# A change to a kernel

A Trainium2 kernel in raw Bass. Each change is traced through the code before it is run; then its result is given, and at the end why.

## The inputs

From the reference program:

~~~python
kernel_name = 'mk_gnn_ffn_d1_gnn_r32_6d5f16'
~~~

The reference program's inputs, by name, type and shape:

~~~text
x: float32 [3125, 256]
src: int32 [53125]
dst: int32 [53125]
L0_gnn_W1: float32 [256, 256]
L0_gnn_a1_src: float32 [4, 64]
L0_gnn_a1_dst: float32 [4, 64]
L0_gnn_b1: float32 [256]
L0_gnn_ln_g: float32 [256]
L0_gnn_ln_b: float32 [256]
L0_gnn_W2: float32 [256, 256]
L0_gnn_a2_src: float32 [1, 256]
L0_gnn_a2_dst: float32 [1, 256]
L0_gnn_b2: float32 [256]
L0_ffn_Wr: float32 [256, 8]
L0_ffn_br: float32 [8]
L0_ffn_ln_g: float32 [8, 256]
L0_ffn_ln_b: float32 [8, 256]
L0_ffn_W1: float32 [8, 256, 1024]
L0_ffn_b1: float32 [8, 1024]
L0_ffn_W2: float32 [8, 1024, 256]
L0_ffn_b2: float32 [8, 256]
~~~

## The kernel

This version passes the check below. Parts that the changes do not touch are left out, as marked.

~~~python
import numpy as np
import concourse.bass as bass
from concourse import mybir
from contextlib import ExitStack
P = 128
N, D = 3125, 256
HEADS, CH = 4, 64
E_IN = 53125
LOOPS = 625
EXPERTS, HID = 8, 1024
SLOPE, EPS = 0.2, 1e-5
NT = (N + P - 1) // P
# ... lines 13 to 21 left out
NW = (N + WIN - 1) // WIN
# ... lines 23 to 30 left out
W1T = HEADS * (CH + 1)
# ... lines 32 to 36 left out
NE, ND = 13, 14
EW, DW = NE * PER_TILE, ND * PER_TILE
CB = ((0, 1),) + tuple((t, min(3, ND - t)) for t in range(1, ND, 3))
B1 = CB[:1 + NE // 3]
B2 = tuple((t, min(2, ND - t)) for t in range(0, ND, 2))
Q1, Q2 = len(B1) * NT, len(B2) * NT
# ... lines 43 to 47 left out
PAIRS, PAIRS2 = (NW - EW) // 2, (NW - DW) // 2
SKIP = PAIRS - PAIRS2
EDGE_TILES = range(ND, NT)
# ... lines 51 to 66 left out
XCHUNKS = (0, 6, 12, 18, NT)
# ... lines 68 to 71 left out
assert PAIRS2 % 2 == 0 and LOOP_ROWS <= NE and (NW - EW) % 2 == 0 and B1[-1][0] + B1[-1][1] == NE
# ... lines 73 to 75 left out
def visits_of(b):
    t0, k = CB[b]
    return [(w, v) for t in range(t0, t0 + k) for w in windows_of(t) for v in range(VISITS)]
FIRST_VISITS = visits_of(0)
N_FIRST = len(FIRST_VISITS)
VISITS_AT = {}
_u = N_FIRST
for _b in range(1, len(CB)):
    for _n, (_w, _v) in enumerate(visits_of(_b)):
        VISITS_AT.setdefault((_b - 1) * NT + _n // PER_STEP, []).append((_w, _v, _u))
        _u += 1
def last_pair(t):
    return min((t - NE + 1) * PER_TILE // 2, PAIRS) - 1
# ... lines 89 to 95 stand in the diff
        table.setdefault(q, []).append(n)
    return table
PAIR1_AT, PAIR2_AT = at_step(PAIR1), at_step(PAIR2)
USES = [("window", w) for t in range(B1[0][0], B1[0][0] + B1[0][1]) for w in windows_of(t)]
for _q in range(Q1):
    USES += [("window", w) for w, v, u in VISITS_AT.get(_q, ()) if v == 0]
# ... lines 102 to 117 stand in the diff
        g.refine = g.root + 1
    groups.sort(key=lambda g: g.refine)
    taken = [q for g in groups for q in g.spread]
    last = 0
    for g in groups:
        g.turn = []
        for i in range(len(g.tiles)):
            q = max(last + 2, g.refine + 1)
            while any(a - 2 < q < a + 3 for a in taken):
                q += 1
            g.turn.append(q)
            last = q
    return groups
def plan2():
    groups = [Group(range(t0, t0 + k), True, NT * (j + 1)) for j, (t0, k) in enumerate(B2)]
    groups += [Group([t], False, PAIR2[last_pair2(t)] + 2) for t in EDGE_TILES]
    groups.sort(key=lambda g: g.end)
    last = turn = 0
    for g in groups:
        g.copy = []
        for i in range(len(g.tiles)):
            last = max(last + 1, g.end + 1 + 2 * i)
# ... lines 140 to 142 left out
        for i in range(len(g.tiles)):
            turn = max(turn + 4, g.norm[-1] + 4)
            g.turn.append(turn)
    return groups
G1, G2 = plan1(), plan2()
def edge_row(t):
    return 3 + (t - NE) % 2
for _t in range(NE, NT - 2):
    _g, _h = (next(g for g in G1 if t in g.tiles) for t in (_t, _t + 2))
    assert _g.turn[_g.tiles.index(_t)] - 1 < _h.norm[_h.tiles.index(_t + 2)]
for _b in range(len(B1) - 1):
    _g, _h = (next(g for g in G1 if B1[b][0] in g.tiles) for b in (_b, _b + 1))
    assert max(_g.turn) - 1 < min(_h.norm)
ORDER1 = [t for g in G1 for t in g.tiles]
ORDER2 = [t for g in G2 for t in g.tiles]
E1 = {t: e for e, t in enumerate(ORDER1)}
E2 = {t: e for e, t in enumerate(ORDER2)}
ROOT1 = {id(g): n for n, g in enumerate(sorted(G1, key=lambda g: g.root))}
END1 = max(g.turn[-1] for g in G1) + 8
END2 = max(g.turn[-1] for g in G2) + 8
def tiles_at(groups, what, q, late=0):
    return [(g, i, t) for g in groups for i, t in enumerate(g.tiles) if i < len(what(g)) and what(g)[i] + late == q]
SPREADS_BEFORE, TURNS_BEFORE = {}, {}
_a = _b = 0
for _q in range(END1):
    for _g, _i, _t in tiles_at(G1, lambda g: g.spread, _q):
        SPREADS_BEFORE["spread", _t], TURNS_BEFORE["spread", _t] = _a, _b
# ... lines 170 to 173 left out
EDGE_ROWS_AT = [1 + 20 * _k for _k in range((len(EDGE_TILES) + 3) // 4)]
ROWS_AT = {_q: f"edge{_k}" for _k, _q in enumerate(EDGE_ROWS_AT)}
for _j in range(1, len(B2)):
    ROWS_AT[(_j - 1) * NT + 9] = _j
ROWS_OF, LOGITS_BEFORE, ROWS_BEFORE = {}, {}, {}
_a, _b = B1[0][1] + 1, 0
for _q in range(END2):
    if _q in ROWS_AT:
        ROWS_OF[_q], LOGITS_BEFORE["rows", _q] = _a, _b
# ... lines 183 to 186 left out
VB2 = [B1[0][1]] + [ROWS_OF[(j - 1) * NT + 9] for j in range(1, len(B2))]
def build(nc, x, src, dst, g_w1, g_a1s, g_a1d, g_b1, g_lng, g_lnb, g_w2, g_a2s, g_a2d, g_b2,
# ... lines 189 to 204 left out
    with ExitStack() as ctx:
# ... lines 206 to 223 left out
        orow = sb("orow", [P, 5, D])
        xr = orow[:, 2:4, :]
# ... lines 226 to 238 left out
        vb0 = sb("vb0", [P, B1[0][1], HEADS, P])
# ... lines 240 to 246 left out
        p2 = sb("p2", [P, NT, 1])
        pu2 = sb("pu2", [P, NT, 1])
        np2 = sb("np2", [P, NT, 1])
        v2 = sb("v2", [P, NT, 1])
# ... lines 251 to 268 left out
        ident = sb("ident", [P, P])
# ... lines 270 to 276 left out
        iota_r = [iota_k] + [sb(f"iota_r{k}", [P, NT * (hi - lo)], f16) for k, (lo, hi) in enumerate(REACH) if k]
# ... lines 278 to 326 left out
        C1 = [arena_u[:, (b % 2) * 9600:(b % 2) * 9600 + NT * k * P].rearrange("p (h n) -> p h n", h=NT) for b, (_, k) in enumerate(CB)]
# ... lines 328 to 354 left out
        vb2 = [vbb[:, k * 256:(k + 1) * 256] for k in range(2)]
        ve2 = vbb[:, 512:512 + len(EDGE_TILES) * P]
        vT = F2[0:NT * HEADS, 0:P]
        Wg = ring_a[:, 0:NT * P].rearrange("p (s n) -> p s n", s=NT)
        OT = spare[:, 0:HEADS * 384].rearrange("p (h n) -> p h n", h=HEADS)
# ... lines 360 to 370 left out
        gb_u = orow[:, 0, 0:KEYS // 2].bitcast(u16).rearrange("p (h d) -> p h d", d=WIN)
# ... lines 372 to 380 left out
        edB = orow[:, 1, 0:P]
        diag = orow[:, 1, P:2 * P]
# ... lines 383 to 388 left out
        bank = [ctx.enter_context(nc.psum_tensor(f"bank{k}", [P, 512], f32)) for k in range(8)]
# ... lines 390 to 414 left out
        s_H = sem("tile_projected")
        s_HS = sem("projection_in_sbuf")
        s_HE = sem("scores_in_sbuf")
# ... lines 418 to 424 left out
        s_ex = sem("weights_ready")
        s_fl = sem("flags_ready")
        s_vt = sem("v_table_ready")
# ... lines 428 to 438 left out
        s_vb = sem("v_rows_spread")
        s_vbs = sem("v_rows_in_sbuf")
# ... lines 441 to 460 left out
        s_on = sem("sums_normalised")
# ... lines 462 to 508 left out
        class Chain:
            def __init__(self, eng, sem_):
                self.eng, self.sem, self.n, self.i = eng, sem_, 0, None
            def link(self, ins):
                self.n += 1
                ins.then_inc(self.sem, 1)
                at = self.n if self.i is None else self.i * self.per + (self.n - self.first * self.per)
                self.eng.wait_ge(self.sem, at)
# ... lines 517 to 522 left out
        def slanted(a, at, dims):
            return bass.AP(a.tensor, a.offset + at, [list(a.ap[0])] + dims)
# ... lines 525 to 540 left out
        def block_of(t):
            return next(b for b, (t0, k) in enumerate(CB) if t0 <= t < t0 + k)
        def tiles1(b):
            return range(CB[b][0], CB[b][0] + CB[b][1])
        def bank_of(use):
            return bank[4 + USE_OF[use] % 2]
        def spread_of(g):
            return g.spread
# ... lines 549 to 554 left out
        def slice_of(g):
            return slice(g.tiles[0], g.tiles[-1] + 1)
        block = ctx.enter_context(nc.Block())
        @block.sync
        def _(sp):
# ... lines 560 to 568 left out
            sp.dma_start(gen.rearrange("(t p) c -> p t c", p=P), h2f[:, 0:W1T].unsqueeze(1).broadcast_to([P, NT, W1T])).then_inc(s_gz, 16)
# ... lines 570 to 575 left out
            def block_rows(b):
                t0, k = B1[b]
                if b > 1:
                    sp.wait_ge(s_r, b * NT)
                sp.dma_start(vb1[:, 0:k, :, :].rearrange("p t h n -> p (t h n)"),
                             v_rows[t0:t0 + k].rearrange("t h n -> (t h n)").unsqueeze(0).partition_broadcast(P)).then_inc(s_vl, 16)
# ... lines 582 to 586 left out
            def store_counts(b):
                for i, t in enumerate(tiles1(b)):
# ... lines 589 to 592 left out
            def load_counts(j):
                t0, k = B2[j]
                for i in range(k):
                    sp.dma_start(C2[j % 2][:, i, :, :], c_all[0, t0 + i]).then_inc(s_cld[j % 2], 16)
# ... lines 597 to 605 left out
            for q in range(END1):
                if q % NT == 0 and 1 < q // NT < len(B1):
                    block_rows(q // NT)
                if q % NT == 1 and 0 < q // NT < len(CB):
                    store_counts(q // NT)
                for g, i, t in tiles_at(G1, norm_of, q, -6):
                    if g.dense:
                        after(sp, s_on, t - 1)
# ... lines 614 to 620 left out
                if q == Q1 + 2:
                    for par in range(2):
                        sp.wait_ge(s_cst[par], 16 * sum(CB[b][1] for b in range(par, len(CB), 2)))
# ... lines 624 to 627 left out
                for g, i, t in tiles_at(G1, turn_of, q, 6):
                    sp.wait_ge(s_HS, NT + E1[t] + 1)
                    sp.wait_ge(s_HE, NT + E1[t] + 1)
# ... lines 631 to 633 left out
            for q in range(END2):
                for g, i, t in tiles_at(G2, copy_of, q, -6):
                    e = E2[t]
                    rows = slice(0, P if t < NT - 1 else LAST)
                    after(sp, s_on, NE + e - 1)
                    sp.dma_start(XB[:, e % 2, 1, :], gen[t * P:(t + 1) * P, :]).then_inc(s_gl2[e % 2], 16)
                    sp.dma_start(xr[rows, e % 2, :], x[t * P:t * P + rows.stop, :]).then_inc(s_xl[e % 2], 16)
                if q % NT == 0 and 0 < q // NT < len(B2) - 1:
# ... lines 642 to 665 left out
        def _(pool):
            pool.memset(ident[:, :], 0.0).then_inc(s_pool, 1)
# ... lines 668 to 672 left out
            pool.affine_select(out=ident[:, :], in_=ident[:, :], compare_op=ALU.not_equal, fill=1.0,
# ... lines 674 to 713 left out
            for par in range(2):
                pool.wait_ge(s_cst[par], 16 * sum(CB[b][1] for b in range(par, len(CB), 2)))
# ... lines 716 to 723 left out
            for n in range(PAIRS + ROW_SLOTS[1], PAIRS + PAIRS2):
# ... lines 725 to 755 left out
        def _(act):
            act.dma_start(w1a[:, :, 0:D], g_w1.rearrange("(k p) n -> p k n", p=P)).then_inc(s_w, 16)
            for k, a in enumerate((g_a1s, g_a1d)):
                act.dma_start(a12[:, 0, k, :], a.rearrange("h c -> (h c)").unsqueeze(0).partition_broadcast(P)).then_inc(s_w, 16)
            act.dma_start(w2a[:, :, 0:D], g_w2.rearrange("(k p) n -> p k n", p=P)).then_inc(s_w, 16)
            for k, a in enumerate((g_a2s, g_a2d)):
# ... lines 762 to 776 left out
            def root_of(tiles, n):
                act.wait_ge(s_var, n)
                act.activation(root[:, tiles], vpe[:, tiles], ACT.Sqrt).then_inc(s_root, 1)
            def window_out(w):
                t = w // PER_TILE
                b = block_of(t)
                act.wait_ge(s_vis, (w + 1) * VISITS)
                if b >= 2 and w == CB[b][0] * PER_TILE:
                    act.wait_ge(s_a, (b - 1) * NT)
                    act.wait_ge(s_cst[b % 2], 16 * sum(CB[a][1] for a in range(b % 2, b - 1, 2)))
                i, wi = t - CB[b][0], w % PER_TILE
                act.activation(C1[b][:, :, i * P + wi * WIN:i * P + (wi + 1) * WIN],
                               bank_of(("window", w))[:, 0:KEYS].rearrange("p (h d) -> p h d", d=WIN), ACT.Copy).then_inc(s_cw, 1)
            def keys_out(g):
# ... lines 791 to 793 left out
                if g == 0:
                    act.activation(lo_s[:, :, :], a, ACT.Copy)
                    act.activation(kk_s[:, :, :].rearrange("p v w -> p w v"), b, ACT.Copy).then_inc(s_lk, 1)
                else:
                    act.activation(idx_e[:, :].rearrange("p (w v) -> p w v", v=PAIR), a, ACT.Copy)
                    act.activation(dst_e[:, :].rearrange("p (w v) -> p w v", v=PAIR), b, ACT.Copy).then_inc(s_lk, 1)
# ... lines 800 to 804 left out
            for n in range(NT + 2):
                if n in (3, 6):
                    chunk_root(n // 3 + 1)
                if n < NT:
                    act.wait_ge(s_T, n + 1)
                    after(act, s_H, n - 3)
                    act.activation(xnT[:, n % 4, :, :], bank[(2, 6)[n % 2]][:, 0:D].rearrange("p (k n) -> p k n", k=2), ACT.Copy).then_inc(s_TS, 1)
                if n == 12:
                    keys_out(0)
                if n >= 2:
                    t = n - 2
                    act.wait_ge(s_H, t + 1)
                    act.activation(sd1[:, :, t, :], bank[(3, 7)[t % 2]][:, D:D + 2 * HEADS].rearrange("p (k h) -> p k h", k=2), ACT.Copy).then_inc(s_HE, 1)
                    act.activation(slots[:, t, 0:W1T].rearrange("p (h c) -> p h c", c=CH + 1)[:, :, 0:CH],
                                   bank[(3, 7)[t % 2]][:, 0:D].rearrange("p (h c) -> p h c", c=CH), ACT.Copy).then_inc(s_HS, 1)
                if n >= 14:
                    while VISITS * (done + 1) <= 2 * (n - 13) and done < N_FIRST // VISITS:
                        window_out(done)
                        done += 1
            while done < N_FIRST // VISITS:
                window_out(done)
                done += 1
            def weights(layer, p, second, v, esm, edm, power):
                act.wait_ge(s_em, layer + 1)
# ... lines 829 to 834 stand in the diff
                        act.dma_start((src_g[1], dst_g[1])[k], a[0:ROWS, :].rearrange("r c -> (r c)").rearrange("(p j) -> p j", p=P)).then_inc(s_ge_in[1], 16)
                    act.dma_start(glx[:, k * 8:k * 8 + LOOP_ROWS], a[ROWS:ROWS + LOOP_ROWS, :].rearrange("r p -> p r"),
                                  allow_slow_non_contiguous=True).then_inc(s_ge_in[layer], 16)
                act.sem_inc(s_gc[layer], 1)
                with act.Fori(0, NT) as t:
                    with act.Fori(0, PER_TILE) as wi:
                        w = t * PER_TILE + wi
                        act.wait_ge(s_gv[layer], w * GBATCH + GBATCH)
                        act.activation(gb_u, bank[4][:, 0:KEYS].rearrange("p (h d) -> p h d", d=WIN), ACT.Copy).then_inc(s_gc[layer], 1)
                        act.wait_ge(s_gc[layer], w + 2)
                        act.dma_start(c_all[1, ds(t, 1), :, :, ds(wi * WIN, WIN)].rearrange("o p h d -> p (o h) d"), gb_u).then_inc(s_ge_in[layer], 16)
                        act.wait_ge(s_ge_in[layer], w * 16 + (48 + 32 * layer))
            def general_layer(layer, heads, width):
                with act.Fori(0, NT) as t:
# ... lines 849 to 857 left out
                    act.activation(XB[:, 0, 0, 0:width], bank[1][:, 0:width], ACT.Copy).then_inc(s_gxs[layer], 1)
# ... lines 859 to 862 left out
            for t in range(B1[0][1]):
                act.wait_ge(s_vb, t + 1)
                act.activation(vb0[:, t, :, :], bank[7][:, :].rearrange("p (h n) -> p h n", h=HEADS), ACT.Copy).then_inc(s_vbs, 1)
# ... lines 866 to 872 left out
            def sums_out(b):
                n = B1[b][1] * P
                after(act, s_tr, B1[b][0])
                for h in range(HEADS):
                    act.wait_ge(s_mm, ((b + 1) * NT - 1) * HEADS + h + 1)
                    act.activation(OT[0:CH + 1, h, 0:n], bank[h][0:CH + 1, 0:n], ACT.Copy).then_inc(s_ot, 1)
            def pair_out(p):
# ... lines 880 to 884 left out
                for h in range(HEADS):
                    ins = act.activation(XE[2 * WIN * k:2 * WIN * (k + 1), i, 0, h * (CH + 1):(h + 1) * (CH + 1)],
                                         bank_of(("pair", p))[2 * WIN * h:2 * WIN * (h + 1), h * (CH + 1):(h + 1) * (CH + 1)], ACT.Copy)
                ins.then_inc(s_qd, 1)
            def hooks1(q):
                for g, i, t in tiles_at(G1, copy_of, q):
                    if g.dense:
                        act.wait_ge(s_tr, t + 1)
                        after(act, s_on, t - 1)
                        act.activation(XB[:, t % 2, 0, :], bank[6][:, 0:W1T], ACT.Copy).then_inc(s_xb, 1)
                for g in G1:
                    if g.root == q:
                        root_of(slice_of(g), 4 + ROOT1[id(g)] + 1)
                for g, i, t in tiles_at(G1, turn_of, q, 2):
                    e = E1[t]
                    act.wait_ge(s_T, NT + e + 1)
                    after(act, s_H, NT + e - 3)
                    for k in range(2):
                        ins = act.activation(xnT[:, e % 4, k, :], bank[6][:, k * P:(k + 1) * P], ACT.Relu,
                                             scale=cols[:, 96 + k:97 + k], bias=cols[:, 98 + k:99 + k])
# ... lines 905 to 911 stand in the diff
            act.wait_ge(s_vbs, B1[0][1])
            q = 0
            for b, (t0, k) in enumerate(B1):
                if b:
                    act.wait_ge(s_vl, 16 * b)
                for s in range(NT):
                    after(act, s_mm, (q - SLOTS1 + 1) * HEADS)
                    for h in range(HEADS):
                        ins = act.activation(S1[q % SLOTS1][:, h * k * P:(h + 1) * k * P].rearrange("p (t n) -> p t n", n=P),
                                             (vb1 if b else vb0)[:, 0:k, h, :], ACT.Copy, scale=u1[:, s, h:h + 1])
# ... lines 922 to 929 left out
                    if q == 8:
                        keys_out(1)
                    hooks1(q)
                    q += 1
            sums_out(len(B1) - 1)
            while q < END1:
                for w, v, u in VISITS_AT.get(q - 2, ()):
                    if v == VISITS - 1:
                        window_out(w)
                for p in PAIR1_AT.get(q - 2, ()):
# ... lines 940 to 953 stand in the diff
                    after(act, s_on, NE + e - 1)
                    if g.dense:
                        j = t // 2
                        act.wait_ge(s_mm, Q1 * HEADS + (j + 1) * NT)
                        sums = bank[(j % 2) * 2 + t % 2]
                    else:
                        act.wait_ge(s_pv, visited(PAIRS + last_pair2(t), PAIR - 1))
                        sums = bank[4 + t % 2]
                    act.activation(XB[:, e % 2, 0, 0:W2T], sums[:, 0:W2T], ACT.Copy).then_inc(s_xb, 1)
                for g, i, t in tiles_at(G2, turn_of, q):
                    e = E2[t]
# ... lines 965 to 980 stand in the diff
                act.wait_ge(s_in, there)
# ... lines 982 to 988 stand in the diff
                    k = B2[j][1]
                    if s == 0:
                        act.wait_ge(s_vbs, VB2[j] + 1)
                    after(act, s_mm, (Q1 * HEADS + m - SLOTS2 + 1) if m >= SLOTS2 else 0)
                    act.activation(S2[m % SLOTS2][:, 0:k * P], vb2[j % 2][:, 0:k * P], ACT.Relu,
                                   scale=pu2[:, s, 0:1], bias=np2[:, s, 0:1]).then_inc(s_r, 1)
                for p in PAIR2_AT.get(m, ()):
                    exponents(p)
                q2 = m - AHEAD_ACT
                if q2 in ROWS_AT:
                    rows_out(ROWS_OF[q2])
# ... lines 1000 to 1002 left out
            for k in range(2):
                for t in range(0, NT, SET):
                    act.wait_ge(s_ob, k * (NT // SET) + t // SET + 1)
                    for tt in range(t, t + SET):
                        ins = act.activation(oha[:, k, tt, :], oha[:, k, tt, :], ACT.Copy, scale=cid[:, k, tt:tt + 1])
# ... lines 1008 to 1021 left out
        def _(pe):
            pe.wait_ge(s_pool, 7)
            pe.wait_ge(s_F, 1)
            for g, (first, step) in enumerate(((0, 1), (EW, 2))):
# ... lines 1026 to 1031 left out
            pe.transpose(bank[5][:, 0:100], vecs[0:100, :], ident[0:100, 0:100]).then_inc(s_vecT, 1)
# ... lines 1033 to 1047 left out
            def keys_T(g):
                pe.wait_ge(s_un, g + 1)
                n = GROUP_N[g]
                for k, f in zip(KEY_BANKS[g], ((f_lo, f_kk), (f_src, f_pdl))[g]):
                    for v in range(GROUP_V[g]):
                        c = GROUP_V[g] - 1 - v if g else PLACE_OF[v]
                        ins = pe.transpose(bank[k][:, c * n:(c + 1) * n], f[0:n, v * P:(v + 1) * P], ident[0:n, 0:n])
                ins.then_inc(s_ut, 1)
            for n in range(NT + 2):
                if n < NT:
                    pe.wait_ge(s_xn, n + 1)
                    after(pe, s_TS, n - 1)
                    for k in range(2):
                        ins = pe.transpose(bank[(2, 6)[n % 2]][:, k * P:(k + 1) * P], xn[:, n % 4, k * P:(k + 1) * P], ident[:, :])
                    ins.then_inc(s_T, 1)
                if n >= 2:
# ... lines 1064 to 1066 left out
                    after(pe, s_HE, t - 1)
                    for k in range(2):
                        ins = pe.matmul(bank[(3, 7)[t % 2]][:, 0:D + 2 * HEADS], xnT[:, t % 4, k, :], w1a[:, k, :], start=(k == 0), stop=(k == 1))
                    ins.then_inc(s_H, 1)
# ... lines 1071 to 1079 left out
            def extremes(layer, heads):
                pe.wait_ge(s_m8, layer + 1)
                pe.transpose(bank[6][0:2 * heads, 0:P], mm8[:, 0:2 * heads], ident[:, :]).then_inc(s_mT, 1)
# ... lines 1083 to 1085 left out
                pe.matmul(bank[6][:, 256:256 + 2 * heads], mx8[0:2 * heads, 0:1].broadcast_to([2 * heads, P]),
                          ident[0:2 * heads, 0:2 * heads], start=True, stop=True).then_inc(s_mb, 1)
# ... lines 1088 to 1097 left out
            pe.wait_ge(s_HE, NT)
            extremes(0, HEADS)
            pe.wait_ge(s_ex, 1)
            for t in range(B1[0][1]):
                after(pe, s_vbs, t)
                for h in range(HEADS):
                    ins = pe.matmul(bank[7][:, h * P:(h + 1) * P], v1[:, t, h:h + 1].broadcast_to([P, P]), ident[:, :], start=True, stop=True)
                ins.then_inc(s_vb, 1)
            pe.wait_ge(s_fl, 1)
            pe.transpose(bank[6][0:NT * HEADS, 0:P], v1[:, :, :].rearrange("p t h -> p (t h)"), ident[:, :]).then_inc(s_vT, 1)
# ... lines 1108 to 1123 left out
            with pe.If(bad1 > 0):
                general_build(0)
                general_layer(0, HEADS, lambda s, h: slots[:, s, h * (CH + 1):(h + 1) * (CH + 1)], CH + 1)
            def pair_visit1(p, m):
# ... lines 1128 to 1130 left out
                sums = bank_of(("pair", p))
                for h in range(HEADS):
                    r, c = slice(h * PW, (h + 1) * PW), slice(h * (CH + 1), (h + 1) * (CH + 1))
                    ins = pe.matmul(sums[r, c], W1C[p % 2][m][:, r], slot_of(p)[0][:, m, c], start=(m == 0), stop=(m == PAIR - 1))
                ins.then_inc(s_pv, 1)
            def hooks1(q):
                for g, i, t in tiles_at(G1, spread_of, q):
                    pe.wait_ge(s_ot, (block_of(t) + 1) * HEADS)
                    after(pe, s_TS, NT + TURNS_BEFORE["spread", t])
                    after(pe, s_xb, SPREADS_BEFORE["spread", t])
# ... lines 1141 to 1147 stand in the diff
                    pe.wait_ge(s_xn, NT + E1[t] + 1)
                    pe.wait_ge(s_TS, NT + TURNS_BEFORE["turn", t])
                    after(pe, s_xb, SPREADS_BEFORE["turn", t])
                    for k in range(2):
                        ins = pe.transpose(bank[6][:, k * P:(k + 1) * P], xn[:, E1[t] % 4, k * P:(k + 1) * P], ident[:, :])
                    ins.then_inc(s_T, 1)
                for g, i, t in tiles_at(G1, turn_of, q, 3):
                    e = E1[t]
                    pe.wait_ge(s_TS, NT + e + 1)
                    pe.wait_ge(s_HS, NT + e)
                    pe.wait_ge(s_HE, NT + e)
                    for k in range(2):
                        ins = pe.matmul(bank[7][:, 0:D + 2], xnT[:, e % 4, k, :], w2a[:, k, :], start=(k == 0), stop=(k == 1))
                    ins.then_inc(s_H, 1)
            q = 0
            for b, (t0, kt) in enumerate(B1):
                w_ = kt * P
                for s in range(NT):
                    work = list(VISITS_AT.get(q, ()))
                    if b == 0:
                        pe.wait_ge(s_scl, s + 1)
                    for h in range(HEADS):
# ... lines 1170 to 1175 left out
                        pe.matmul(bank[h][0:CH + 1, 0:w_], slots[:, s, h * (CH + 1):(h + 1) * (CH + 1)], S1[q % SLOTS1][:, h * w_:(h + 1) * w_],
                                  start=(s == 0), stop=(s == NT - 1)).then_inc(s_mm, 1)
                        for p in PAIR1_AT.get(q, ()):
                            pair_visit1(p, h)
                    if q == 6:
                        pe.wait_ge(s_vTs, 1)
                        keys_T(1)
                    for p in PAIR1_AT.get(q, ()):
                        pair_visit1(p, PAIR - 1)
                    hooks1(q)
                    q += 1
# ... lines 1187 to 1195 stand in the diff
            pe.wait_ge(s_cw, DW)
            pe.wait_ge(s_qd, PAIRS)
# ... lines 1198 to 1207 stand in the diff
                    pe.wait_ge(s_vbs, ROWS_OF[q])
                    pe.wait_ge(s_HE, 2 * NT + LOGITS_BEFORE["rows", q])
                    if isinstance(what, str):
                        spread_rows(EDGE_TILES[int(what[-1]) * 4:int(what[-1]) * 4 + 4])
                    else:
                        spread_rows(range(B2[what][0], B2[what][0] + B2[what][1]))
            def edge_pairs2(p):
                t = ND + p // (P // PW)
                if p % (P // PW) == 0 and t - 2 >= ND:
                    pe.wait_ge(s_xb, NE + E2[t - 2] + 1)
# ... lines 1218 to 1224 left out
            def hooks2(q):
                for g, i, t in tiles_at(G2, turn_of, q):
                    e = E2[t]
                    pe.wait_ge(s_xn, 2 * NT + e + 1)
                    pe.wait_ge(s_TS, 2 * NT + e)
                    for k in range(2):
                        ins = pe.transpose(bank[6][:, k * P:(k + 1) * P], xn[:, e % 4, k * P:(k + 1) * P], ident[:, :])
                    ins.then_inc(s_T, 1)
                for g, i, t in tiles_at(G2, turn_of, q, 3):
                    e = E2[t]
                    pe.wait_ge(s_TS, 2 * NT + e + 1)
                    pe.wait_ge(s_HE, 2 * NT + e)
                    pe.wait_ge(s_vbs, ROWS_BEFORE[t])
                    for k in range(2):
# ... lines 1239 to 1245 stand in the diff
                    if s == 0 and j >= 2:
                        pe.wait_ge(s_xb, NE + E2[B2[j - 2][0] + B2[j - 2][1] - 1] + 1)
                    pe.wait_ge(s_a, Q1 + q2 + 1)
                    for i in range(kt):
                        ins = pe.matmul(bank[(j % 2) * 2 + i][:, 0:W2T], S2[q2 % SLOTS2][:, i * P:(i + 1) * P], h2t[:, s, 0:W2T],
                                        start=(s == 0), stop=(s == NT - 1))
                    ins.then_inc(s_mm, 1)
                    rows_at(q2)
                    for p in PAIR2_AT.get(q2, ()):
                        if p % 2:
# ... lines 1256 to 1274 left out
            pe.transpose(bank[7][:, 0:SLOT_COLS], slot_n, ident[0:SLOT_COLS, 0:SLOT_COLS]).then_inc(s_om, 1)
            def tokens_T(g):
                pe.wait_ge(s_xg, g * 16 + 16)
                for k in range(2):
                    ins = pe.transpose(bank[2][:, k * P:(k + 1) * P], xg[:, k * P:(k + 1) * P], ident[:, :])
# ... lines 1280 to 1305 left out
        def _(v):
# ... lines 1307 to 1344 left out
            for g, n in enumerate(GROUP_N):
                ins = v.tensor_copy(st_v[0:n, g, :], bank[4][0:n, 2 * g:2 * g + 2])
            link(ins)
            for g, n in enumerate(GROUP_N):
                ins = v.tensor_copy(r0_i[0:n, g:g + 1], st_v[0:n, g, 0:1])
            link(ins)
            for g, n in enumerate(GROUP_N):
                ins = v.tensor_scalar(r0_i[0:n, g:g + 1], r0_i[0:n, g:g + 1], 5, None, ALU.arith_shift_right)
            link(ins)
            for g, n in enumerate(GROUP_N):
                ins = v.tensor_copy(r0_f[0:n, g:g + 1], r0_i[0:n, g:g + 1])
            link(ins)
            for g, n in enumerate(GROUP_N):
# ... lines 1358 to 1366 left out
            for k, (lo, hi) in enumerate(REACH):
                if k:
                    v.tensor_copy(iota_r[k][:, :].rearrange("p (h d) -> p h d", h=NT), iota_k[:, :].rearrange("p (h d) -> p h d", d=WIN)[:, :, lo:hi])
            for g, n in enumerate(GROUP_N):
                ins = v.scalar_tensor_tensor(r0_f[0:n, g:g + 1], r0_f[0:n, g:g + 1], -float(RUN), st_v[0:n, g, 1:2], ALU.mult, ALU.add)
            link(ins)
            for g, n in enumerate(GROUP_N):
# ... lines 1374 to 1379 left out
            def row_stats(source, tiles):
                for t in tiles:
                    ins = v.bn_stats(st6[:, t, :], source(t))
                link(ins)
                for t in tiles:
                    ins = v.bn_aggr(mv[:, t, :], st6[:, t, :])
                link(ins)
            def ask_root(tiles):
                link(v.tensor_scalar(vpe[:, tiles], mv[:, tiles, 1], EPS, None, ALU.add))
                v.sem_inc(s_var, 1)
            def refine(tiles, n):
                v.wait_ge(s_root, n)
                link(v.reciprocal(rstd[:, tiles], root[:, tiles]))
                link(v.tensor_tensor(tmp_c[:, tiles], rstd[:, tiles], rstd[:, tiles], ALU.mult))
                link(v.tensor_tensor(tmp_c[:, tiles], tmp_c[:, tiles], vpe[:, tiles], ALU.mult))
                link(v.tensor_scalar(tmp_c[:, tiles], tmp_c[:, tiles], -0.5, 1.5, ALU.mult, ALU.add))
                link(v.tensor_tensor(rstd[:, tiles], rstd[:, tiles], tmp_c[:, tiles], ALU.mult))
            def inverse_roots(tiles):
                r, y, c = rv2[:, :, tiles], ry2[:, :, tiles], rc2[:, :, tiles]
                y_i = y.bitcast(i32)
                v.tensor_scalar(rv2[:, 0, tiles], mv[:, tiles, 1], EPS, None, ALU.add)
                link(v.tensor_scalar(rv2[:, 1, tiles], mv[:, tiles, 1], 1.0 + EPS, EPS * EPS, ALU.mult, ALU.add))
# ... lines 1402 to 1407 left out
                link(v.tensor_tensor(rt2[:, tiles], rv2[:, 1, tiles], ry2[:, 1, tiles], ALU.mult))
                link(v.tensor_tensor(rt2[:, tiles], rt2[:, tiles], ry2[:, 0, tiles], ALU.mult))
            def chunk_stats(c):
# ... lines 1411 to 1413 left out
                tiles = slice(XCHUNKS[c], XCHUNKS[c + 1])
                row_stats(lambda t: slots[:, t, 0:D], range(tiles.start, tiles.stop))
                ask_root(tiles)
# ... lines 1417 to 1475 left out
            def onehots(w, k, u):
                if k == 0:
                    after(v, s_vis, (w - 3) * VISITS)
                    v.tensor_tensor(ohs[:, w % 4, :, :], iota_b[:, :].unsqueeze(1).broadcast_to([P, VISITS, P]),
                                    lo_s[:, w, :].unsqueeze(2).broadcast_to([P, VISITS, P]), ALU.is_equal)
# ... lines 1481 to 1513 left out
            link(v.memset(slots[:, :, 0:W1T].rearrange("p t (h c) -> p t h c", c=CH + 1)[:, :, :, CH:CH + 1], 1.0))
            def tables(layer, heads, es, ed, p, npv, vv):
# ... lines 1516 to 1524 left out
                top_ = M8[:, 0:heads].unsqueeze(1).broadcast_to([P, NT, heads])
                v.tensor_tensor(npv[:, :, :], es[:, :, :], top_, ALU.subtract)
                link(v.tensor_tensor(vv[:, :, :], ed[:, :, :], top_, ALU.add))
                v.tensor_scalar(npv[:, :, :], npv[:, :, :], -SPREAD - 4.0, None, ALU.max)
                if layer:
                    v.tensor_scalar(nm2[:, 0:1], M8[:, 0:1], -1.0, None, ALU.mult)
                    v.tensor_scalar(nm2[:, 1:2], M8[:, 0:1], -SLOPE, None, ALU.mult)
                link(v.tensor_scalar(vv[:, :, :], vv[:, :, :], 0.0, None, ALU.max))
                v.sem_inc(s_em, 1)
                link(v.tensor_tensor(fl_f[:, 0:heads], M8[:, 0:heads], M8[:, heads:2 * heads], ALU.add))
                link(v.tensor_reduce(fl_f[:, 0:1], fl_f[:, 0:heads], AX.X, ALU.max))
                link(v.tensor_scalar(fl_f[:, 0:1], fl_f[:, 0:1], SPREAD, None, ALU.is_gt))
                if layer == 0:
                    link(v.tensor_reduce(fl_f[:, 1:2], bank[6][:, 272:276], AX.X, ALU.add))
                    link(v.tensor_tensor(fl_f[:, 0:1], fl_f[:, 0:1], fl_f[:, 1:2], ALU.add))
                else:
# ... lines 1541 to 1549 stand in the diff
                    ins.then_inc(s_gch[layer], 1)
                    v.wait_ge(s_gch[layer], n)
                v.wait_ge(s_ge_in[layer], 32 + 32 * layer)
                d_i, s_i, pk, (g_dl, g_ok) = dst_g[layer], src_g[layer], pk_g[layer], dl_g[layer]
                at_once(v.memset(gd_f, float(NO_DST)), 1)
                at_once(v.memset(glo_f, 0.0), 2)
                at_once(v.memset(ghi_f, 0.0), 3)
                v.tensor_scalar(gd_f[:, 0:ROWS], d_i[:, :], float(NO_DST), None, ALU.min)
                at_once(v.tensor_scalar(gd_f[:, ROWS:ROWS + LOOP_ROWS], glx[:, 8:8 + LOOP_ROWS], float(NO_DST), None, ALU.min), 4)
                n = 4
                for of, at in ((s_i[:, :], slice(0, ROWS)), (glx[:, 0:LOOP_ROWS], slice(ROWS, ROWS + LOOP_ROWS))):
# ... lines 1561 to 1567 left out
                def onehots_of(jj):
                    for k in range(4):
                        col = jj * 4 + k
                        lo = glo_f[:, col:col + 1] if isinstance(col, int) else glo_f[:, ds(col, 1)]
                        kk = gkk_f[:, col:col + 1] if isinstance(col, int) else gkk_f[:, ds(col, 1)]
# ... lines 1573 to 1589 left out
            def general_layer(layer, heads, es, ed):
                ed_flat = ed[:, :, :].rearrange("p t h -> p (t h)")
                with v.Fori(0, NT) as t:
                    for h in range(heads):
# ... lines 1594 to 1596 left out
                        v.tensor_scalar(diag, ident[:, :], ed_flat[:, ds(th, 1)], None, ALU.mult).then_inc(s_gdi[layer], 1)
# ... lines 1598 to 1621 left out
            v.wait_ge(s_HE, NT)
# ... lines 1623 to 1626 left out
            v.sem_inc(s_vt, 1)
            v.wait_ge(s_vT, 1)
            v.tensor_copy(vT, bank[6][0:NT * HEADS, 0:P]).then_inc(s_vTs, 1)
            def scale(t):
                row = slots[:, t, 0:W1T].rearrange("p (h c) -> p h c", c=CH + 1)
                v.tensor_tensor(row, row, p1[:, t, :].unsqueeze(2).broadcast_to([P, HEADS, CH + 1]), ALU.mult).then_inc(s_scl, 1)
# ... lines 1633 to 1635 left out
            def hits(n, first):
# ... lines 1637 to 1639 left out
                if first:
                    v.tensor_tensor(hit[:, :].rearrange("p (e h d) -> p e h d", e=PAIR, h=HEADS),
                                    place[:, :, :].unsqueeze(2).broadcast_to([P, PAIR, HEADS, SPANW]),
                                    to.unsqueeze(3).broadcast_to([P, PAIR, HEADS, SPANW]), ALU.is_equal)
                    return hit[:, :].rearrange("p (g d) -> p g d", d=SPANW)
                o = hit[:, 0:PAIR * PW].rearrange("p (e d) -> p e d", e=PAIR)
                v.tensor_tensor(o, iota_w[:, 1:1 + PW].unsqueeze(1).broadcast_to([P, PAIR, PW]), to.broadcast_to([P, PAIR, PW]), ALU.is_equal)
                return o
            def pair_weights1(p):
# ... lines 1649 to 1658 left out
                link(v.tensor_tensor(w.rearrange("p (e h) d -> p e h d", h=HEADS),
                                     g[:, :, W1T:T1W].unsqueeze(3).broadcast_to([P, PAIR, HEADS, SPANW]),
# ... lines 1661 to 1663 left out
            def pair_weights2(p):
# ... lines 1665 to 1669 left out
                if k == 0 and (t - ND) % 4 == 0:
                    v.wait_ge(s_vbs, ROWS_OF[EDGE_ROWS_AT[(t - ND) // 4]] + 1)
# ... lines 1672 to 1675 left out
                w = W2[k]
                def of_edge(a):
                    return a.unsqueeze(2).broadcast_to([P, PAIR, PW])
                c = (t - ND) * P + k * PW
                link(v.tensor_tensor(w, of_edge(pe2[:, n % 2, 1, :]), ve2[:, c:c + PW].unsqueeze(1).broadcast_to([P, PAIR, PW]), ALU.mult))
                link(v.tensor_tensor(w, w, of_edge(pe2[:, n % 2, 0, :]), ALU.max))
                v.tensor_tensor(w, w, o, ALU.mult).then_inc(s_pw, 1)
            def hooks1(q):
                for g, i, t in tiles_at(G1, norm_of, q):
                    if g.dense:
# ... lines 1686 to 1692 stand in the diff
                        X = XE[:, i, ds(bad1, 1), :]
                        o, s_done = orow[:, edge_row(t), :], s_oe
                    X = X.rearrange("p o (h c) -> p (o h) c", c=CH + 1)
                    rd = rden[:, i % 2, :]
                    link(v.tensor_scalar(rd, X[:, :, CH], 1e-37, None, ALU.max))
                    link(v.reciprocal(rd, rd))
                    link(v.tensor_tensor(o.rearrange("p (h c) -> p h c", c=CH), X[:, :, 0:CH],
                                         rd.unsqueeze(2).broadcast_to([P, HEADS, CH]), ALU.mult))
                    v.sem_inc(s_done, 1)
                    link(v.tensor_tensor(o, o, b1r[:, :], ALU.add))
                    row_stats(lambda _: o, [t])
                for g in sorted(G1, key=lambda g: ROOT1[id(g)]):
                    if g.norm[-1] == q:
                        ask_root(slice_of(g))
                for g in G1:
                    if g.refine == q:
                        refine(slice_of(g), 4 + ROOT1[id(g)] + 1)
# ... lines 1710 to 1716 stand in the diff
                    v.tensor_copy(es2[:, t, :], bank[7][:, D:D + 1])
                    v.tensor_copy(ed2[:, t, :], bank[7][:, D + 1:D + 2]).then_inc(s_HE, 1)
            onehots_at(0)
            scale(0)
            scale(1)
            q = 0
            for b, (t0, k) in enumerate(B1):
                for s in range(NT):
                    if s == 0:
                        v.wait_ge(s_cw, (t0 + k) * PER_TILE)
                        for t in range(t0, min(t0 + k, LOOP_ROWS)):
                            m = min(P, LOOPS - t * P)
                            c = C1[b][0:m, t, (t - t0) * P:(t - t0 + 1) * P]
                            link(v.tensor_tensor(c, c, ident[0:m, :], ALU.add))
# ... lines 1731 to 1733 left out
                    v.scalar_tensor_tensor(a, a, 1.0, C1[b][:, s, 0:k * P].unsqueeze(1).broadcast_to([P, HEADS, k * P]),
                                           ALU.max, ALU.mult).then_inc(s_a, 1)
                    if b == 0 and s + 2 < NT:
                        scale(s + 2)
# ... lines 1738 to 1749 left out
            v.wait_ge(s_HE, 2 * NT)
            wide2 = tables(1, 1, es2, ed2, p2, np2, v2)
# ... lines 1752 to 1754 left out
            v.sem_inc(s_vt, 1)
            def hooks2(q):
                for g, i, t in tiles_at(G2, norm_of, q):
# ... lines 1758 to 1767 left out
                    v.sem_inc(s_on, 1)
# ... lines 1769 to 1779 left out
                for g, i, t in tiles_at(G2, turn_of, q, 5):
                    v.wait_ge(s_H, 2 * NT + E2[t] + 1)
                    v.scalar_tensor_tensor(lg[:, t, :], bank[7][:, 384:384 + EXPERTS], rt2[:, t:t + 1], brr[:, :], ALU.mult, ALU.add).then_inc(s_HE, 1)
            for m in range(END2 + AHEAD_DVE):
                if m < Q2:
                    j, s = divmod(m, NT)
                    k = B2[j][1]
                    if s == 0:
                        v.wait_ge(s_cld[j % 2], 16 * sum(B2[a][1] for a in range(j % 2, j + 1, 2)))
                    v.wait_ge(s_r, Q1 + m + 1)
                    a = S2[m % SLOTS2][:, 0:k * P].rearrange("p (t n) -> p t n", n=P)
                    v.scalar_tensor_tensor(a, a, p2[:, s, 0:1], C2[j % 2][:, 0:k, s, :], ALU.add, ALU.mult).then_inc(s_a, 1)
# ... lines 1792 to 1794 left out
            i8 = iota_m8[:, :].unsqueeze(1).broadcast_to([P, NT, EXPERTS])
# ... lines 1796 to 1802 left out
            link(v.tensor_tensor(cid[:, :, :], cid[:, :, :], valid[:, :].unsqueeze(1).broadcast_to([P, 2, NT]), ALU.mult))
            v.wait_ge(s_HE, 3 * NT)
            def over_e(a):
                return a.unsqueeze(2).broadcast_to([P, NT, EXPERTS])
# ... lines 1807 to 1840 left out
            link(v.tensor_tensor(pos_e[:, :, :], pos_e[:, :, :], ebase[:, :].unsqueeze(1).broadcast_to([P, NT, EXPERTS]), ALU.add))
# ... lines 1842 to 1849 left out
            for k in range(2):
                for t in range(0, NT, SET):
                    m = slice(t, t + SET)
                    v.tensor_tensor(ohb[:, k, m, :], iota_p[:, :].unsqueeze(1).broadcast_to([P, SET, P]),
                                    pb[:, k, m].unsqueeze(2).broadcast_to([P, SET, P]), ALU.is_equal)
                    v.tensor_tensor(oha[:, k, m, :], iota_p[:, 0:SLOT_COLS].unsqueeze(1).broadcast_to([P, SET, SLOT_COLS]),
                                    pa[:, k, m].unsqueeze(2).broadcast_to([P, SET, SLOT_COLS]), ALU.is_equal).then_inc(s_ob, 1)
# ... lines 1857 to 1862 left out
            def token_indices(g):
                v.tensor_copy(gi[:, :], slot_g[:, ds(g, 1)] if not isinstance(g, int) else slot_g[:, g:g + 1]).then_inc(s_gi, 1)
            def expert_input(g, e):
                v.wait_ge(s_xT, g + 1)
                for k in range(2):
                    gain, bias = ((cols[:, 64 + k:65 + k], cols[:, 80 + k:81 + k]) if isinstance(e, int) else
# ... lines 1869 to 1871 left out
            def gate_indices(g):
                v.tensor_copy(gk[:, :], slot_c[:, ds(g, 1)] if not isinstance(g, int) else slot_c[:, g:g + 1]).then_inc(s_gk, 1)
# ... lines 1874 to 1939 left out
~~~

## The check

Each version is built for the chip and then run in the instruction-level simulator with its race detector on. The run must end, and the outputs must be finite and agree with the reference within bounds. A version can fail by a data race, a semaphore race, a deadlock, NaN or inf, wrong values, a read of memory that it has not written, or a refusal by the build. The simulator fills memory that was never written with NaN and refuses most reads of bytes that still belong to an earlier tile. The race detector takes semaphore waits and drains, with what follows from them, as order. Queue order serves between TensorE's matmuls and transposes, except in the row-tile case below; on another engine it does not order a compute instruction's write after an earlier compute instruction's read, whatever the distance. It also counts as data races, when nothing orders them, two engines on one PSUM bank and 32-partition quadrant, reads included; two matmuls from different row tiles of one tiling mode into one bank and quadrant; and two Pool instructions in which different Q7 cores both read or both write the same 16 partitions, the cores being counted from each operand's start partition. A wait on an engine's compute instruction covers its earlier compute instructions. Most reads of SBUF or PSUM bytes last written under another tensor's name are refused, padding included.

## Change 1, to the kernel above

~~~diff
--- before.py
+++ after.py
@@ -89,7 +89,7 @@
 def last_pair2(t):
     return last_pair(t) - SKIP
 PAIR1 = [28 + p * 86 // PAIRS for p in range(PAIRS)]
-PAIR2 = [3 + p * 164 // PAIRS2 for p in range(PAIRS2)]
+PAIR2 = [8 + p * 158 // PAIRS2 for p in range(PAIRS2)]
 def at_step(steps):
     table = {}
     for n, q in enumerate(steps):
@@ -102,16 +102,17 @@
     USES += [("pair", p) for p in PAIR1_AT.get(_q, ())]
 USE_OF = {_use: _n for _n, _use in enumerate(USES)}
 class Group:
-    def __init__(self, tiles, dense, end):
-        self.tiles, self.dense, self.end = list(tiles), dense, end
+    def __init__(self, tiles, dense, end, late=0):
+        self.tiles, self.dense, self.end, self.late = list(tiles), dense, end, late
 def plan1():
-    groups = [Group(range(t0, t0 + k), True, NT * (b + 1)) for b, (t0, k) in enumerate(B1)]
+    groups = [Group(range(t0, t0 + k), True, NT * (b + 1)) for b, (t0, k) in enumerate(B1[:-1])]
+    groups += [Group([B1[-1][0] + i], True, NT * len(B1), 2 * i) for i in range(B1[-1][1])]
     for t in range(NE, NT, 2):
         tl = range(t, min(t + 2, NT))
         groups.append(Group(tl, False, PAIR1[last_pair(tl[-1])]))
     for g in groups:
         n = len(g.tiles)
-        g.spread = [g.end + 1 + 2 * i for i in range(n)] if g.dense else []
+        g.spread = [g.end + 1 + g.late + 2 * i for i in range(n)] if g.dense else []
         g.copy = [q + 2 for q in g.spread]
         g.norm = [q + 3 for q in g.spread] if g.dense else [g.end + 3 + i for i in range(n)]
         g.root = g.norm[-1] + 1
@@ -829,6 +830,9 @@
                 act.activation(v[:, :, :], edm, ACT.Exp, scale=SLOPE - 1.0).then_inc(s_ex, 1)
                 act.activation(p[:, :, :], esm, ACT.Exp)
                 act.activation(second, esm, ACT.Exp, scale=power).then_inc(s_ex, 1)
+                if layer:
+                    act.wait_ge(s_ex, 4)
+                    act.activation(np2[:, :, :], p2[:, :, :], ACT.Copy, scale=-1.0).then_inc(s_ex, 1)
             def general_build(layer):
                 for k, a in enumerate((src, dst)):
                     if layer:
@@ -905,7 +909,7 @@
                     ins.then_inc(s_TS, 1)
                 for g, i, t in tiles_at(G1, turn_of, q, 5):
                     e = E1[t]
-                    act.wait_ge(s_HE, NT + e + 1)
+                    act.wait_ge(s_H, NT + e + 1)
                     act.activation(h2t[:, t, 0:D], bank[7][:, 0:D], ACT.Copy).then_inc(s_HS, 1)
             act.wait_ge(s_vecT, 2)
             act.wait_ge(s_vt, 1)
@@ -940,14 +944,24 @@
                     pair_out(p)
                 hooks1(q)
                 q += 1
+            def rows_out(n):
+                act.wait_ge(s_vb, n + 1)
+                what = next((what for q, what in ROWS_AT.items() if ROWS_OF[q] == n), 0)
+                if isinstance(what, str):
+                    k = int(what[-1])
+                    m = len(EDGE_TILES[k * 4:k * 4 + 4]) * P
+                    act.activation(ve2[:, k * 512:k * 512 + m], bank[7][:, 0:m], ACT.Copy).then_inc(s_vbs, 1)
+                else:
+                    m = B2[what][1] * P
+                    act.activation(vb2[what % 2][:, 0:m], bank[7][:, 0:m], ACT.Copy).then_inc(s_vbs, 1)
             weights(1, p2, pu2[:, :, :], v2, np2[:, :, :], v2[:, :, :], SLOPE)
+            rows_out(B1[0][1])
             act.wait_ge(s_fl, 2)
             wide2 = act.value_load(flags[0:1, 1:2], min_val=0, max_val=1)
             with act.If(wide2 > 0):
                 general_build(1)
                 general_layer(1, 1, W2T)
             act.sem_inc(s_gen, 1)
-            act.wait_ge(s_vt, 2)
             def hooks2(q):
                 for g, i, t in tiles_at(G2, copy_of, q):
                     e = E2[t]
@@ -965,16 +979,6 @@
                     act.wait_ge(s_T, 2 * NT + e + 1)
                     after(act, s_H, 2 * NT + e - 3)
                     act.activation(xnT[:, e % 4, :, :], bank[6][:, 0:D].rearrange("p (k n) -> p k n", k=2), ACT.Copy).then_inc(s_TS, 1)
-            def rows_out(n):
-                act.wait_ge(s_vb, n + 1)
-                what = next((what for q, what in ROWS_AT.items() if ROWS_OF[q] == n), 0)
-                if isinstance(what, str):
-                    k = int(what[-1])
-                    m = len(EDGE_TILES[k * 4:k * 4 + 4]) * P
-                    act.activation(ve2[:, k * 512:k * 512 + m], bank[7][:, 0:m], ACT.Copy).then_inc(s_vbs, 1)
-                else:
-                    m = B2[what][1] * P
-                    act.activation(vb2[what % 2][:, 0:m], bank[7][:, 0:m], ACT.Copy).then_inc(s_vbs, 1)
             def exponents(p):
                 n = PAIRS + p
                 g, s_in, there = slot_of(n)
@@ -982,7 +986,6 @@
                 after(act, s_pw, n - 1)
                 act.activation(pe2[:, n % 2, 0, :], g[:, :, W2T], ACT.Exp, bias=nm2[:, 0:1])
                 act.activation(pe2[:, n % 2, 1, :], g[:, :, W2T], ACT.Exp, bias=nm2[:, 1:2], scale=SLOPE).then_inc(s_pe, 1)
-            rows_out(B1[0][1])
             for m in range(END2 + AHEAD_ACT):
                 if m < Q2:
                     j, s = divmod(m, NT)
@@ -1141,7 +1144,7 @@
                     if t == 0:
                         pe.wait_ge(s_lk, 2)
                     for h in range(HEADS):
-                        ins = pe.transpose(bank[6][:, h * (CH + 1):(h + 1) * (CH + 1)], OT[0:CH + 1, h, i * P:(i + 1) * P],
+                        ins = pe.transpose(bank[6][:, h * (CH + 1):(h + 1) * (CH + 1)], OT[0:CH + 1, h, (t - CB[block_of(t)][0]) * P:(t - CB[block_of(t)][0] + 1) * P],
                                            ident[0:CH + 1, 0:CH + 1])
                     ins.then_inc(s_tr, 1)
                 for g, i, t in tiles_at(G1, turn_of, q):
@@ -1187,9 +1190,15 @@
             while q < END1:
                 hooks1(q)
                 q += 1
+            def spread_rows(tiles):
+                for i, t in enumerate(tiles):
+                    ins = pe.matmul(bank[7][:, i * P:(i + 1) * P], v2[:, t, 0:1].broadcast_to([P, P]), ident[:, :], start=True, stop=True)
+                ins.then_inc(s_vb, 1)
             pe.wait_ge(s_HS, 2 * NT)
             pe.wait_ge(s_HE, 2 * NT)
             extremes(1, 1)
+            pe.wait_ge(s_ex, 3)
+            spread_rows(range(B2[0][0], B2[0][0] + B2[0][1]))
             pe.wait_ge(s_fl, 2)
             wide2 = pe.value_load(flags[0:1, 1:2], min_val=0, max_val=1)
             pe.wait_ge(s_ot, len(B1) * HEADS)
@@ -1198,10 +1207,6 @@
             with pe.If(wide2 > 0):
                 general_build(1)
                 general_layer(1, 1, lambda s, h: h2t[:, s, 0:W2T], W2T)
-            def spread_rows(tiles):
-                for i, t in enumerate(tiles):
-                    ins = pe.matmul(bank[7][:, i * P:(i + 1) * P], v2[:, t, 0:1].broadcast_to([P, P]), ident[:, :], start=True, stop=True)
-                ins.then_inc(s_vb, 1)
             def rows_at(q):
                 if q in ROWS_AT:
                     what = ROWS_AT[q]
@@ -1239,7 +1244,6 @@
                         ins = pe.matmul(bank[7][:, 384:384 + EXPERTS], xnT[:, e % 4, k, :], wr[:, k, :], start=(k == 0), stop=(k == 1))
                     ins.then_inc(s_H, 1)
             pe.wait_ge(s_vt, 2)
-            spread_rows(range(B2[0][0], B2[0][0] + B2[0][1]))
             q2 = 0
             for j, (t0, kt) in enumerate(B2):
                 for s in range(NT):
@@ -1541,9 +1545,8 @@
                     link(v.tensor_tensor(fl_f[:, 0:1], fl_f[:, 0:1], flags[:, 0:1], ALU.add))
                 link(v.tensor_scalar(flags[:, layer:layer + 1], fl_f[:, 0:1], 0.0, None, ALU.is_gt))
                 v.sem_inc(s_fl, 1)
-                v.wait_ge(s_ex, 2 * layer + 2)
-                if layer:
-                    link(v.tensor_scalar(npv[:, :, :], p[:, :, :], -1.0, None, ALU.mult))
+                if layer == 0:
+                    v.wait_ge(s_ex, 2)
                 return v.value_load(flags[0:1, layer:layer + 1], min_val=0, max_val=1)
             def general_build(layer):
                 def at_once(ins, n):
@@ -1686,7 +1689,7 @@
                         v.wait_ge(s_xb, t + 1)
                         v.wait_ge(s_gl[t % 2], 16 * (t // 2 + 1))
                         X = XB[:, t % 2, ds(bad1, 1), :]
-                        o, s_done = orow[:, i, :], s_on
+                        o, s_done = orow[:, t - CB[block_of(t)][0], :], s_on
                     else:
                         v.wait_ge(s_qd, last_pair(t) + 1)
                         v.wait_ge(s_ge1[i], 16 * ((t - NE) // 2 + 1))
@@ -1710,7 +1713,7 @@
                 for g, i, t in tiles_at(G1, turn_of, q, -1):
                     e = E1[t]
                     after(v, s_T, NT + e - 3)
-                    o = orow[:, i, :] if g.dense else orow[:, edge_row(t), :]
+                    o = orow[:, t - CB[block_of(t)][0], :] if g.dense else orow[:, edge_row(t), :]
                     v.tensor_scalar(xn[:, e % 4, :], o, mv[:, t, 0:1], rstd[:, t:t + 1], ALU.subtract, ALU.mult).then_inc(s_xn, 1)
                 for g, i, t in tiles_at(G1, turn_of, q, 4):
                     v.wait_ge(s_H, NT + E1[t] + 1)
~~~

### Trace

1. The hunks in order.
 - `PAIR2` becomes `8 + p * 158 // PAIRS2`, which moves the layer-2 pair steps.
 - `Group` gains `late`. In `plan1` the last block of `B1` becomes one group per tile, spread at `g.end + 1 + g.late`.
 - `weights` on Activation: for layer 1, `np2 = -p2` is added, with `s_ex` raised once more.
 - `hooks1` on Activation, turn + 5: the wait before the copy of `bank[7]` into `h2t` changes from `s_HE` to `s_H`.
 - Activation: `rows_out` is defined earlier, `rows_out(B1[0][1])` runs straight after `weights(1, ...)`, and `wait_ge(s_vt, 2)` goes.
 - Two deletions on Activation: the old definition and the old call.
 - TensorE spread: the `OT` columns are indexed by the tile's place in its block.
 - TensorE: `spread_rows` is defined earlier and its first call follows `wait_ge(s_ex, 3)`. The old definition and call go.
 - `tables` on Vector: the negation into `npv` goes, and the `s_ex` wait is kept for layer 0 only.
 - Vector: the row of `orow` is chosen by block place, in the norm and in the turn.

2. `PAIR2`. The first step is 8 and the last is below 166. Q2 is 7 blocks times NT = 25, so 175, and all pair steps stay inside it. `at_step` and `plan2` recompute from the list. This closes as far as the printed lines go.

3. `plan1`. CB is (0,1), (1,3), (4,3), (7,3), (10,3), (13,1), and `B1` is its first five entries, so Q1 = 125. The last block gives groups [10], [11], [12] with `late` 0, 2, 4. Spreads are 126, 128, 130, the same steps as the old `g.end + 1 + 2 * i`. Copies are 128, 130, 132 and norms 129, 131, 133. Roots are now 130, 132, 134 instead of one at 134. Does the numbering of roots agree on both engines? Vector calls `ask_root` in `ROOT1` order at `norm[-1]`, which is one step before the root. Activation loops over `G1`, sorted by `refine = root + 1`, and waits `4 + ROOT1[...] + 1`. Both sorts are stable, so ties keep one order. `slice_of(g)` is one tile wide. Closed.

4. Indices that used `i`. With one-tile groups `i` is 0. `OT` columns become (t - 10) * P, so 0, 128, 256, inside the 384 columns that `sums_out` fills. For older groups t - t0 equals the old `i`. `orow` rows are 0, 1, 2 for tiles 10, 11, 12, and edge rows are 3 and 4. `rden[:, i % 2]` is now row 0 for all three, but each norm goes through `link`, which waits on Vector's own chain, so the next write of `rd` follows the previous read. Closed.

5. `weights(1, p2, pu2, v2, np2, v2, SLOPE)`. Layer 0 leaves `s_ex` at 2. The exponential into `v2` makes 3. `p2` and `pu2` are written from `esm = np2`, making 4. Then `act.wait_ge(s_ex, 4)` precedes the copy that reads `p2` and overwrites `np2`. Activation's semaphores rise on completion and the wait covers the earlier instruction on that engine, so both the read of `p2` and the reuse of `np2` are ordered. The copy makes 5. No printed wait asks for an exact lower value.

6. Who orders the later reads of `np2` and `pu2` now that `wait_ge(s_vt, 2)` is gone? At m = 0 the code does `act.wait_ge(s_vbs, VB2[0] + 1)`, with VB2[0] = B1[0][1] = 1. The second rise of `s_vbs` comes from `rows_out(1)`, issued after the `np2` copy on the same engine, so that wait covers it. Vector's read of `p2` follows `s_r`, raised by a later Activation instruction. `nm2` is written before `s_em` rises to 2, which `weights` waits for. Closed.

7. `spread_rows` on TensorE. It reads `v2` after `s_ex` >= 3, the exponential into `v2`. It writes `bank[7]` after `s_HS` >= 2 NT and `s_HE` >= 2 NT, so both earlier readers of the bank are finished. It raises `s_vb` to 2, which `rows_out(1)` awaits. Is there a cycle? Activation needs `s_em` 2 for `weights`. TensorE needs `s_ex` 3, which Activation supplies before it waits for `s_vb`. `extremes(1, 1)` precedes `s_em` and needs only Vector. No cycle. The write of `vb2[0]` comes after `s_vb`, itself after `s_ex` 3, which covers Activation's earlier reads of the row buffer.

8. `tables`. Vector raises `s_vt` without waiting for `s_ex` 4. TensorE's wait on `s_vt` 2 no longer implies the exponentials, but its `S2` operands come under `s_a`, after `s_r`. Closed for the printed reads.

9. The wait at turn + 5. TensorE writes `bank[7][:, 0:D + 2]` at turn + 3 and raises `s_H` to NT + e + 1. Vector at turn + 4 does `v.wait_ge(s_H, NT + E1[t] + 1)` and then `v.tensor_copy(es2[:, t, :], bank[7][:, D:D + 1])` and the `ed2` copy, which raises `s_HE` to NT + e + 1. Activation at turn + 5 now does `act.wait_ge(s_H, NT + e + 1)` and reads `bank[7][:, 0:D]`. The columns are 0..255 against 256 and 257, all in the one 2 KiB bank, all 128 partitions. The Trainium skill's PSUM page says that ScalarE and VectorE reads of one bank and quadrant collide even at disjoint columns. Are the two reads ordered some other way?

10. First test: TensorE's own waits before that matmul are `s_HS` and `s_HE` at NT + e, the previous tile only. They say nothing about tile e's Vector reads. For e = 0 both readers are released by `s_H` = NT + 1 = 26.

11. Second test: pacing by the main loop. Activation at step q waits for `s_mm` of step q - SLOTS1, which implies Vector's `s_a` of that step. Vector's copies are issued in its `hooks1` at turn + 4, after the `s_a` of turn + 4, so a lagging ring does not cover them at Activation's step turn + 5. Some lines of that loop are left out, so the tail gives the cleaner case.

12. Third test: tile 12, or any last turn T, at q > Q1. Activation's last printed waits for this tile before step T + 5 are `s_T` and `after(act, s_H, ...)` at T + 2, then nothing but `s_H` at T + 5. Vector at T + 4 waits only for `s_H`. Nothing makes Activation's copy wait for Vector's, and nothing makes Vector's two copies wait for Activation's: no wait on `s_HS` for this tile precedes them. The removed `s_HE` wait was the only edge. The suspicion stands.

13. Weighing. The regrouping, the early `spread_rows` and the `s_ex` chain all close. The two reads of `bank[7]` by Activation and Vector are unordered at least for the last turn of layer 1, on every schedule, and the detector counts two engines on one bank and quadrant, reads included. No build refusal or deadlock was found ahead of it. The forecast is a data race in the form of a PSUM bank conflict.

Verdict before the run: it fails with a data race (chance of passing: 3 in 100).

### Result

The version failed with a data race.

~~~text
PsumBankConflict: PSUM bank conflict (core 0): Activation READ(bank7) and the earlier DVE READ(bank7) both use PSUM bank 7, partitions 0-31, and nothing orders them: the earlier instruction is DVE instruction #494 and engine Activation is only synchronized with DVE instructions through #480.
Prior Instruction I-11457 : DVE TensorCopy out=[dt.float32@ed2_set:[[25, 128], [1, 1]]] in=[dt.float32@bank7_set+257:[[512, 128], [1, 1]]]  update:S[scores_in_sbuf]++1
Current Instruction I-3208 : ACT Activation wait:S[tile_projected]>=26 out=[dt.float32@h2t_set:[[6450, 128], [1, 256]]] in=[dt.float32@bank7_set:[[512, 128], [1, 256]], 0, 1, 0] func=ActivationFunctionType.Copy  update:S[projection_in_sbuf]++1
~~~

## Trying a fix

Step 12 found it. Activation I-3208, released by `tile_projected` >= 26, and the earlier DVE I-11457 reading column 257 share `bank7`. Activation is synchronized with DVE only through #480, short of #494. The `s_HE` wait must return; no other printed turn carries this slip.

~~~diff
--- before.py
+++ after.py
@@ -910,5 +910,5 @@
                 for g, i, t in tiles_at(G1, turn_of, q, 5):
                     e = E1[t]
-                    act.wait_ge(s_H, NT + e + 1)
+                    act.wait_ge(s_HE, NT + e + 1)
                     act.activation(h2t[:, t, 0:D], bank[7][:, 0:D], ACT.Copy).then_inc(s_HS, 1)
             act.wait_ge(s_vecT, 2)
~~~

`s_HE` at NT + e + 1 rises with Vector's `ed2` copy and covers the `es2` copy before it, so both reads end before Activation reads the bank. Vector waits only for `s_H` there, so no cycle forms. The remaining risk is a hidden fault in the moved pairs, the one-tile groups or the early `spread_rows`; their printed waits close, but some reuse lines are left out. Chance of passing: 88 in 100.

The patched version passed the check.

The pass confirms that `act.wait_ge(s_HE, NT + e + 1)` closes the reported conflict and that no second fault hid behind it in the simulator; the patched version was not run on a chip. It cures the fault and gives up only the move of that wait to `s_H`; the overlap of the two reads that the move allowed was the fault itself. A wait on this tile's `s_HS` before Vector's two copies, with Activation left on `s_H`, would also order the reads. Whether it would close a cycle rests partly on left-out lines, and it was not run.

## Why change 1 failed

The deciding rule is in the check's text: two engines on one PSUM bank and quadrant need order, reads included. Before the change `s_HE`, raised by Vector's second copy, kept Activation's read behind both. A chip can be harmed: the Trainium skill's PSUM page measures a ScalarE read with a VectorE read on one bank and quadrant as raising `PSUM_COLLISION` and mostly returning wrong data. This kernel on a chip: not run.

The trace in hindsight. The forecast before the run was right, by the real cause. Step 9 decided it by setting the two `bank[7]` reads side by side. Step 10 gave the first tile's value, 26, which the message prints. Step 12 chose tile 12 in the tail as the cleaner case, while the message names the first tile.

Step 10 is incomplete in saying that TensorE waits on the previous tile only: `pe.wait_ge(s_TS, NT + e + 1)` also stands before the matmul, but it follows Activation's write of `xnT` and orders neither read of `bank[7]`.

Step 8 ("without waiting for `s_ex` 4") leans on lines left out just before `v.sem_inc(s_vt, 1)`. Step 11 leans on left-out lines of the loops for where Vector's hooks are issued and for TensorE's wait on `s_a`. Step 7's "needs only Vector" leans on the partly omitted `extremes`.

The patched version differs from the failing one only in this wait. Its pass shows that the remaining changes, taken together, pass the simulator; none of them was tested alone.

To carry over. When a wait before a PSUM read is moved from another reader's semaphore to the producer's, check whether the old wait also kept two engines' reads of that bank and quadrant apart, even at disjoint columns.
